# A change to a kernel

A Trainium2 kernel in raw Bass. Each change is traced through the code before it is run; then its result is given, and at the end why.

## The inputs

From the reference program:

~~~python
kernel_name = 'mk_perceiver_d1_seqx_r4_1a2707'
~~~

The reference program's inputs, by name, type and shape:

~~~text
x: float32 [4, 256, 256]
ctx_768: float32 [4, 4096, 192]
L0_xattn_wq: float32 [256, 256]
L0_xattn_bq: float32 [256]
L0_xattn_wk: float32 [256, 192]
L0_xattn_bk: float32 [256]
L0_xattn_wv: float32 [256, 192]
L0_xattn_bv: float32 [256]
L0_xattn_wo: float32 [256, 256]
L0_xattn_bo: float32 [256]
L0_attn_w_qkv: float32 [256, 768]
L0_attn_b_qkv: float32 [768]
L0_attn_w_out: float32 [256, 256]
L0_attn_b_out: float32 [256]
L0_ffn_Wr: float32 [256, 16]
L0_ffn_br: float32 [16]
L0_ffn_W1: float32 [16, 256, 1024]
L0_ffn_b1: float32 [16, 1024]
L0_ffn_W2: float32 [16, 1024, 256]
L0_ffn_b2: float32 [16, 256]
~~~

## The kernel

This version passes the check below. Parts that the changes do not touch are left out, as marked.

~~~python
from contextlib import ExitStack
import numpy as np
import concourse.bass as bass
from concourse import mybir
F32 = mybir.dt.float32
BF16 = mybir.dt.bfloat16
F32R = mybir.dt.float32r
U32 = mybir.dt.uint32
I32 = mybir.dt.int32
ACT = mybir.ActivationFunctionType
ALU = mybir.AluOpType
AX_X = mybir.AxisListType.X
P = 128
BATCH, SEQ, EMB = 4, 256, 256
KV, CTX = 4096, 192
HEADS, HD = 16, 16
TOK = BATCH * SEQ
# ... lines 18 to 24 stand in the diff
KT = KV // P
# ... lines 26 to 35 stand in the diff
HALF = 32
WIN = P + HALF
BANKS, HID, NSEL = 16, 1024, 2
HC = HID // P
SLOT_TILES = NSEL * TOK // P + BANKS - 1
LAST = GROUPS - 1
# ... lines 42 to 48 stand in the diff
EARLY_FROM = 12
S_BANKS = (0, 2)
M_BANKS = (4, 5, 6)
X_BANK, O_BANK = 6, 7
class Tally:
    def __init__(self, sem):
        self.sem, self.n = sem, 0
    def up(self):
        self.n += 1
        return self.sem
def side_jobs(n):
    jobs = []
# ... lines 61 to 74 stand in the diff
        jobs.append(("sum", g))
    if at == 10 and 0 <= g < LAST:
        jobs.append(("norm", g))
    b, hg = divmod(g, NG)
    if at == 18 and hg == NG - 1 and 0 <= b < BATCH - 1:
        jobs.append(("out", b))
    return jobs
S_JOBS = [("k", 0)]
for _n in range(-LEAD, STEPS):
    S_JOBS += ([("s", _n)] if _n >= 0 else []) + side_jobs(_n)
S_NO = {job: n for n, job in enumerate(S_JOBS)}
# ... lines 86 to 92 left out
def v_tiles(j):
    p, i = divmod(j, CH // P)
    return 8 * p + i, 8 * p + CH // P + i
def slot(chunk):
    return (chunk + SLOT_OFF) % SLOTS
# ... lines 98 to 116 left out
class Space:
    def __init__(self, nc, at):
        self.nc, self.at = nc, at
    def tile(self, name, shape, dt=F32):
        n = int(np.prod(shape))
        size = (n * (2 if dt == BF16 else 4) + 31) // 32 * 32
        v = self.nc.alloc_sbuf_tensor_at(name, [P, n], dt, offset=self.at)[:, :]
        self.at += size
        assert self.at <= self.nc.sbuf_usable_end, (name, self.at)
        if len(shape) == 2:
            v = v.rearrange("p (a b) -> p a b", a=shape[0])
        elif len(shape) == 3:
            v = v.rearrange("p (a b c) -> p a b c", a=shape[0], b=shape[1])
        return v
def build(nc, a, out, scratch):
    ctx = ExitStack()
    with ctx:
        def semaphore(name):
            return ctx.enter_context(nc.semaphore(name))
        def semaphores(*names):
            return [semaphore(n) for n in names]
        psum = ctx.enter_context(nc.psum_tensor("psum", [P, 8 * CH], F32))
        def bank(i, n=1):
            return psum[:, i * CH:(i + n) * CH]
        sp_all = Space(nc, (nc.sbuf_base + 31) // 32 * 32)
# ... lines 142 to 147 stand in the diff
        var = sp_all.tile("var", (TT,))
        sq = sp_all.tile("sq", (TT,))
        o_raw = sp_all.tile("o_raw", (SEQ,))
        o_norm = sp_all.tile("o_norm", (NG, SEQ))
        kept = sp_all.at
# ... lines 153 to 163 stand in the diff
        wts = [s1.tile(f"wts{i}", (GH * SEQ,)) for i in range(NW)]
# ... lines 165 to 172 stand in the diff
        orec = s1.tile("orec", (BT, GH))
        inverse = s1.tile("inverse", (SEQ,))
        bk = s1.tile("bk", (NG,))
        bq = s1.tile("bq", (KE,))
# ... lines 177 to 184 stand in the diff
        xn1 = Space(nc, wts_at - TT * EMB * 4).tile("xn1", (TT, EMB))
        s0 = Space(nc, wts_at)
        xT1 = s0.tile("xT1", (KE, TOK))
        qf = s0.tile("qf", (KE, TOK))
        s3 = Space(nc, kept)
# ... lines 190 to 203 left out
        before = s3.tile("before", (P,), BF16)
# ... lines 205 to 214 left out
        both = s3.tile("both", (TT, BANKS), BF16)
        earlier = s3.tile("earlier", (TT + 1, BANKS), BF16)
        routed = s3.at
        assert routed <= after_first
        s2 = Space(nc, after_first)
        xn2 = s2.tile("xn2", (TT, EMB))
        xT2 = s2.tile("xT2", (KE, TOK))
        wqkv = s2.tile("wqkv", (KE, 3 * EMB))
        wo2 = s2.tile("wo2", (NG, EMB))
# ... lines 224 to 236 stand in the diff
        wt2 = [s2.tile(f"wt2_{i}", (GH, WIN)) for i in range(3)]
        s2 = Space(nc, after_first - 4 * GH * P * 4)
        wTa = [s2.tile(f"wTa{i}", (GH * P,)) for i in range(2)]
        wTb = [s2.tile(f"wTb{i}", (GH * P,)) for i in range(2)]
# ... lines 241 to 270 left out
        yout = [s4.tile(f"yout{i}", (EMB,)) for i in range(YRING)]
        picked = s4.tile("picked", (2 * TT, EMB))
        dve_seq, pool_seq = semaphores("dve_seq", "pool_seq")
        ld_tok0, ld_tok1, ld_const, ld_wk, ld_wq, ld_w, ld_b, ld_c, ld_kones = semaphores(
# ... lines 275 to 287 stand in the diff
            "pe_lastnorm", "dve_lastnorm", "pe_lastout", "dve_lastx")
        x_free, act_ocopy2, pe_norm2, dve_omul2, dve_norm2, pe_out2 = semaphores(
            "x_free", "act_ocopy2", "pe_norm2", "dve_omul2", "dve_norm2", "pe_out2")
        dve_rows2, pe_early, dve_early, pool_vones2 = semaphores("dve_rows2", "pe_early", "dve_early", "pool_vones2")
        pe_half, dve_mask, pool_mask, pool_edge = semaphores("pe_half", "dve_mask", "pool_mask", "pool_edge")
        pe_s2, dve_s2, dve_nmax, act_w2, pe_ta, pe_tb, act_ta, act_tb, pe_v2 = semaphores(
            "pe_s2", "dve_s2", "dve_nmax", "act_w2", "pe_ta", "pe_tb", "act_ta", "act_tb", "pe_v2")
        dve_rows3, st_rows, pe_t3, act_t3, pe_lg, dve_sub, act_prob, dve_both = semaphores(
            "dve_rows3", "st_rows", "pe_t3", "act_t3", "pe_lg", "dve_sub", "act_prob", "dve_both")
        pool_none, pool_ones, pool_before = semaphores("pool_none", "pool_ones", "pool_before")
        pe_count, pe_rank, dve_owner, dve_atrow, pe_pair, dve_from, dve_to, dve_gate = semaphores(
# ... lines 299 to 301 left out
        pe_x, dve_xT, pe_up, act_h, dve_h, pe_y, dve_y = semaphores(
            "pe_x", "dve_xT", "pe_up", "act_h", "dve_h", "pe_y", "dve_y")
        st_y = [semaphore(f"st_y{i}") for i in range(YRING)]
        pe_gT, dve_gT, pe_b2, dve_b2, dve_out, st_o = semaphores(
# ... lines 306 to 312 stand in the diff
            return S_NO[job] + 1
        def s_bank(job, n=1):
# ... lines 315 to 359 stand in the diff
                    for j in range(BT):
# ... lines 361 to 372 stand in the diff
                bank_pair(job)
                e.wait_ge(dve_rows1, TT)
                for j in range(TT - BT):
                    t = e.transpose(s_bank(job, 2)[:, j * P:(j + 1) * P], xn1[:, BT + j, k * P:(k + 1) * P], identf)
                t.then_inc(pe_s, 1)
            def q_rest(m):
                job, n = ("q", m), (TOK - SEQ) // 2
                bank_pair(job)
                e.wait_ge(act_s, done(("turn1", 1)))
                for half in range(2):
                    for k in range(KE):
                        t = e.matmul(s_bank(job, 2)[:, half * CH:half * CH + n], wq[:, k, m * P:(m + 1) * P],
                                     xT1[:, k, SEQ + half * n:SEQ + (half + 1) * n], start=(k == 0), stop=(k == KE - 1))
                t.then_inc(pe_s, 1)
            def max_pair(m):
# ... lines 388 to 394 stand in the diff
                    e.wait_ge(ld_q[g % 3], q_landed(g))
                    e.wait_ge(pool_qzero, g + 1)
                if m == 0:
                    e.wait_ge(act_q, KE)
                    e.wait_ge(ld_kones, 32)
                if m:
                    e.wait_ge(dve_max, 2 * m - 1)
                for i in range(2):
                    e.matmul(bank(M_BANKS[(2 * m + i) % 3]), queries[g % 3][64 * i:64 * i + STK, hh, qt * P:(qt + 1) * P],
                             keys[64 * i:64 * i + STK, hh, slot(g * NCH + c)], start=True, stop=True).then_inc(pe_max, 1)
# ... lines 405 to 414 stand in the diff
                bank_pair(("s", n))
                if t == 0:
                    e.wait_ge(act_s, done(("neg", g)))
                c, at = slot(n // 4), n % 4 * P
# ... lines 419 to 423 left out
                m.then_inc(pe_s, 1)
            def weigh(n):
                g, t = divmod(n, KT)
                b, hg = divmod(g, NG)
# ... lines 428 to 432 left out
                if hg == 0 and t % 8 < CH // P:
                    e.wait_ge(act_s, done(("v", b, t // 8 * (CH // P) + t % 8)))
                e.wait_ge(act_s, done(("s", n)))
# ... lines 436 to 440 left out
            def sum_rows(g):
# ... lines 442 to 446 left out
                i.then_inc(pe_s, 1)
# ... lines 448 to 499 left out
            def turn_half(half, k, dst):
                e.wait_ge(dve_rows2, TT // 2 * (half + 1) if half else (BATCH - 1) * BT)
# ... lines 502 to 514 left out
            def early(j):
                dst = bank(M_BANKS[j % 2])
                if j == 0:
                    e.wait_ge(ld_b, 16 * 7)
                    e.wait_ge(dve_max, 2 * STEPS)
# ... lines 520 to 524 left out
                    i = turn_half(0, j, dst)
                elif j < 6:
                    i = qk_half(0, j - 2, dst)
                else:
# ... lines 529 to 536 stand in the diff
                if 0 <= n < STEPS:
                    scores(n)
                if n + LEAD < STEPS:
                    max_pair(n + LEAD)
# ... lines 541 to 551 left out
            e.wait_ge(act_ocopy, GROUPS)
            e.matmul(bank(X_BANK)[:, 0:SEQ], lsel, o_raw, start=True, stop=True).then_inc(pe_lastnorm, 1)
# ... lines 554 to 567 left out
            def softmax2(u):
                b, hg, qt = u // 8, (u // 2) % 4, u % 2
# ... lines 570 to 581 left out
            def turn2(u):
# ... lines 583 to 594 left out
                for j in range(GH):
                    i = e.matmul(bank(5)[lo:lo + HALF, j * P:(j + 1) * P], wt2[r][:, j, edge_at:edge_at + HALF],
                                 identf, start=True, stop=True)
                i.then_inc(pe_tb, 1)
            def weigh2(u):
                b, hg, qt = u // 8, (u // 2) % 4, u % 2
# ... lines 601 to 688 left out
            def up(j):
                e.wait_ge(ld_w12[j % RING], 48 * (j // RING + 1))
                e.wait_ge(dve_xT, j + 1)
                for hb in range(2):
                    if j > 1:
                        e.wait_ge((act_h, dve_h)[hb], j - 1)
                    for q in range(HC // 2):
                        hc = hb * (HC // 2) + q
                        for k in range(KE):
                            i = e.matmul(bank(2 * (j % 2) + hb)[:, q * P:(q + 1) * P],
                                         w1s[j % RING][:, k, hc * P:(hc + 1) * P], xTt[j % 2][:, k],
                                         start=(k == 0), stop=(k == KE - 1))
                    i.then_inc(pe_up, 1)
# ... lines 702 to 727 left out
            for i in range(TT):
                if i > 1:
                    e.wait_ge(dve_b2, i - 1)
                e.matmul(bank(2 + i % 2)[:, 0:EMB], gT[0:BANKS, i * P:(i + 1) * P], b2[0:BANKS],
# ... lines 732 to 760 stand in the diff
                    t, last = v_tiles(j)
                    if b:
                        e.wait_ge(pe_pv, (b * NG - 1) * KT + last + 1)
                    i = e.activation(
# ... lines 765 to 768 left out
                elif kind == "q":
                    n = (TOK - SEQ) // 2
                    i = e.activation(qf[:, job[1], SEQ:].rearrange("p (h t) -> p h t", h=2),
                                     s_bank(job, 2).rearrange("p (h t) -> p h t", h=2)[:, :, 0:n], ACT.Identity,
                                     bias=bq[:, job[1]:job[1] + 1])
# ... lines 774 to 780 stand in the diff
                    i = e.activation(sums, src[:, 0:BT * GH], ACT.Copy)
                elif kind == "norm":
                    if job[1]:
                        e.wait_ge(pool_omul, job[1])
# ... lines 785 to 789 left out
                i.then_inc(act_s, 1)
            def ocopy(g):
                e.wait_ge(pe_pv, (g + 1) * KT)
                if g:
                    e.wait_ge(pool_omul, g)
                e.activation(o_raw, bank(O_BANK)[:, 0:SEQ], ACT.Copy).then_inc(act_ocopy, 1)
            def ocopy2(n):
                e.wait_ge(pe_v2, 2 * n + 2)
                if n:
                    e.wait_ge(dve_omul2, n)
                else:
                    e.wait_ge(dve_lastnorm, 1)
                e.activation(o_raw, bank(O_BANK)[:, 0:SEQ], ACT.Copy).then_inc(act_ocopy2, 1)
# ... lines 803 to 815 stand in the diff
                if n > KT and n % KT == 1:
                    ocopy(n // KT - 1)
                for job in side_jobs(n):
                    empty(job)
# ... lines 820 to 828 left out
            def turned(u):
# ... lines 830 to 833 left out
                e.activation(wTa[u % 2], bank(4), ACT.Copy).then_inc(act_ta, 1)
# ... lines 835 to 837 left out
                e.activation(wTb[u % 2][lo:lo + HALF], bank(5)[lo:lo + HALF], ACT.Copy).then_inc(act_tb, 1)
            def turned3(b):
# ... lines 840 to 842 left out
                e.activation(xT3.rearrange("p k t -> p (k t)"), bank(X_BANK), ACT.Copy).then_inc(x_free, 1)
            def probs(part):
                sl = slice(part * TT // 2, (part + 1) * TT // 2)
                e.wait_ge(dve_sub, part + 1)
                e.activation(prob[:, sl], logit[:, sl], ACT.Exp).then_inc(act_prob, 1)
# ... lines 848 to 861 left out
            for j in range(SLOT_TILES):
# ... lines 863 to 865 left out
                for q in range(HC // 2):
                    i = e.activation(hid[j % 2][:, q], bank(2 * (j % 2))[:, q * P:(q + 1) * P], ACT.Relu,
                                     bias=b1s[j % RING][:, q:q + 1])
# ... lines 869 to 876 left out
        def _(e):
            own = Tally(dve_seq)
            def statistics(tiles):
                sl = slice(tiles[0], tiles[-1] + 1)
                for i in tiles:
                    e.bn_stats(stats[:, i], x[:, i]).then_inc(own.up(), 1)
                e.wait_ge(dve_seq, own.n)
                for i in tiles:
                    e.bn_aggr(mv[:, i], stats[:, i]).then_inc(own.up(), 1)
                e.wait_ge(dve_seq, own.n)
                e.tensor_scalar_add(var[:, sl], mv[:, sl, 1], EPS).then_inc(own.up(), 1)
            def root(tiles):
                sl = slice(tiles[0], tiles[-1] + 1)
                v, r, s = var[:, sl], rstd[:, sl], sq[:, sl]
                e.wait_ge(dve_seq, own.n)
                e.tensor_scalar(r.bitcast(I32), v.bitcast(I32), -0.5, ROOT_BITS, ALU.mult, ALU.add).then_inc(own.up(), 1)
                for _ in range(3):
                    e.wait_ge(dve_seq, own.n)
                    e.tensor_tensor(s, r, r, ALU.mult).then_inc(own.up(), 1)
                    e.wait_ge(dve_seq, own.n)
                    e.tensor_tensor(s, s, v, ALU.mult).then_inc(own.up(), 1)
                    e.wait_ge(dve_seq, own.n)
                    e.tensor_scalar(s, s, -0.5, 1.5, ALU.mult, ALU.add).then_inc(own.up(), 1)
                    e.wait_ge(dve_seq, own.n)
                    e.tensor_tensor(r, r, s, ALU.mult).then_inc(own.up(), 1)
            def apply(xn, tiles, done):
                e.wait_ge(dve_seq, own.n)
                for i in tiles:
                    e.tensor_scalar(xn[:, i], x[:, i], mv[:, i, 0:1], rstd[:, i:i + 1],
                                    ALU.subtract, ALU.mult).then_inc(done, 1)
            def max_one(m, i):
# ... lines 908 to 911 left out
                hq = (2 * i + hh) * 2 + qt
                e.wait_ge(pe_max, n + 1)
                e.reduce_max(part_max[g % 2][:, hq, c:c + 1], bank(M_BANKS[n % 3]), AX_X).then_inc(dve_max, 1)
            def max_end(g):
                e.wait_ge(dve_max, 2 * KT * (g + 1))
                e.tensor_reduce(neg_max, part_max[g % 2], AX_X, ALU.max, negate=True).then_inc(own.up(), 1)
# ... lines 918 to 927 stand in the diff
                if g:
                    e.wait_ge(pe_s, done(("norm", g - 1)))
                e.reciprocal(orec.rearrange("p t h -> p (t h)"), sums).then_inc(dve_orec, 1)
            def last_norm():
                e.wait_ge(pe_s, done(("out", BATCH - 2)))
                e.wait_ge(pe_lastnorm, 1)
                e.reciprocal(o_norm[:, NG - 1], bank(X_BANK)[:, 0:SEQ]).then_inc(x_free, 1)
                e.wait_ge(x_free, X_NO["norm"] + 1)
                e.tensor_tensor(o_norm[:, NG - 1], o_raw, o_norm[:, NG - 1], ALU.mult).then_inc(own.up(), 1)
                e.wait_ge(dve_seq, own.n)
                e.tensor_scalar_add(o_norm[:, NG - 1], o_norm[:, NG - 1], bv[:, NG - 1:NG]).then_inc(dve_lastnorm, 1)
            def norm2(n):
                b, hg = divmod(n, NG)
# ... lines 941 to 945 left out
                e.reciprocal(o_norm[:, hg], bank(X_BANK)[:, 0:SEQ]).then_inc(x_free, 1)
                e.wait_ge(x_free, X_NO["norm2", n] + 1)
                e.tensor_tensor(o_norm[:, hg], o_raw, o_norm[:, hg], ALU.mult).then_inc(dve_omul2, 1)
                e.wait_ge(dve_omul2, n + 1)
                e.tensor_scalar_add(o_norm[:, hg], o_norm[:, hg], bv2[:, hg:hg + 1]).then_inc(dve_norm2, 1)
            def add_out2(b):
                rows = x[:, b * BT:(b + 1) * BT]
                e.wait_ge(pool_bias, TT + (BATCH - 1) * BT)
                e.wait_ge(pe_out2, b + 1)
                e.tensor_tensor(rows, bank(X_BANK).rearrange("p (t c) -> p t c", t=BT), rows, ALU.add).then_inc(x_free, 1)
            def add_last(first, to):
                for qt in range(BT):
                    i = (BATCH - 1) * BT + qt
                    e.wait_ge(pool_bias, TT if first else 2 * TT)
                    e.wait_ge(pe_lastout, (0 if first else BT) + qt + 1)
                    e.tensor_tensor(x[:, i], bank(to[qt])[:, 0:EMB], x[:, i], ALU.add).then_inc(dve_lastx, 1)
            def turned_half(half, k, src, done):
                e.tensor_copy(xT2[:, k, half * CH:(half + 1) * CH], src).then_inc(done, 1)
            def qk_half(half, m, src, done):
                to = (q2 if m < KE else k2)[:, m % KE, half * CH:(half + 1) * CH]
                e.tensor_scalar(to, src, bqkv[:, m:m + 1], QSCALE if m < KE else 1.0, ALU.add, ALU.mult).then_inc(done, 1)
# ... lines 967 to 969 left out
            def early(j):
                src = bank(M_BANKS[j % 2])
# ... lines 972 to 992 left out
            for n in range(-LEAD, STEPS):
# ... lines 994 to 1001 left out
                if n == LAST * KT + 1:
                    first = range((BATCH - 1) * BT)
# ... lines 1004 to 1018 left out
            def softmax2(u):
                r, qt = u % 3, u % 2
                src = bank(2 * (u % 2), 2).rearrange("p (h w) -> p h w", h=GH)[:, :, 0:WIN]
# ... lines 1022 to 1038 left out
            def subtract(part):
                sl = slice(part * TT // 2, (part + 1) * TT // 2)
# ... lines 1041 to 1045 left out
            def choose(part):
                some, nt = range(part * TT // 2, (part + 1) * TT // 2), TT // 2
                sl = slice(some[0], some[-1] + 1)
# ... lines 1049 to 1130 left out
            src = tiles
            for n, d in enumerate((1, 2, 4, 8)):
# ... lines 1133 to 1136 left out
                src = dst
# ... lines 1138 to 1203 left out
            def result(j):
# ... lines 1205 to 1207 left out
                e.tensor_copy(yout[j % YRING], bank(4 + j % 2)[:, 0:EMB]).then_inc(dve_y, 1)
# ... lines 1209 to 1217 left out
            for i in range(TT):
                e.wait_ge(pe_b2, i + 1)
                e.tensor_tensor(x[:, i], bank(2 + i % 2)[:, 0:EMB], x[:, i], ALU.add).then_inc(dve_b2, 1)
# ... lines 1221 to 1225 left out
                        e.scalar_tensor_tensor(x[:, i], picked[:, c * TT + i], top8[:, i, c:c + 1], x[:, i],
                                               ALU.mult, ALU.add).then_inc(dve_out, 1)
                        e.wait_ge(dve_out, 2 * i + c + 1)
        @block.gpsimd
        def _(e):
# ... lines 1231 to 1252 stand in the diff
                    e.wait_ge(pe_s, done(("s", (g - 2) * KT - 1)))
                    e.wait_ge(pool_low, len([j for j in S_JOBS[:S_NO["s", (g - 2) * KT + 1] + 1] if j[0] == "k"]))
# ... lines 1255 to 1261 stand in the diff
                        i.then_inc(pool_qzero, 1)
                e.wait_ge(pool_seq, own.n)
                e.wait_ge(pool_qzero, g + 1)
            def norm(g):
                b, hg = divmod(g, NG)
                if b:
                    e.wait_ge(pe_s, done(("out", b - 1)))
                e.wait_ge(act_s, done(("norm", g)))
                e.tensor_tensor(o_norm[:, hg], o_raw, inverse, ALU.mult).then_inc(pool_omul, 1)
                e.wait_ge(pool_omul, g + 1)
                e.tensor_scalar_add(o_norm[:, hg], o_norm[:, hg], bv[:, hg:hg + 1]).then_inc(pool_norm, 1)
            def add_out(b):
                e.wait_ge(act_s, done(("out", b)))
                rows = x[:, b * BT:(b + 1) * BT]
                e.tensor_tensor(rows, rows, otmp, ALU.add).then_inc(pool_xadd, 1)
            def add_bias(tiles, bias):
                for i in tiles:
                    e.tensor_tensor(x[:, i], x[:, i], bias, ALU.add).then_inc(pool_bias, 1)
            e.memset(key_low.bitcast(F32), 1.0).then_inc(pool_ones1, 1)
# ... lines 1281 to 1288 stand in the diff
                for job in side_jobs(n):
# ... lines 1290 to 1296 stand in the diff
                        add_bias(range(TT), bo_bc)
                    elif job[0] == "norm":
                        norm(job[1])
                        if job[1] == 0:
# ... lines 1301 to 1305 left out
            e.wait_ge(pe_s, S_NO["s", LAST * KT])
            e.memset(vals2.rearrange("p t (h w) -> p t h w", w=VW)[:, :, :, HD], 1.0).then_inc(pool_vones2, 1)
            e.wait_ge(ld_b, 16 * 7)
            e.wait_ge(dve_rows2, (BATCH - 1) * BT)
# ... lines 1310 to 1325 left out
            def load_rows(j):
                if j >= XRING:
                    e.wait_ge(pe_x, j - XRING + 1)
                e.indirect_dma_start(xin[j % XRING], None, scratch["rows_x"],
                                     bass.IndirectOffsetOnAxis(ap=from_row[:, j:j + 1], axis=0)).then_inc(
# ... lines 1331 to 1340 left out
            for s in range(SLOT_TILES + 2):
                if s + 3 < SLOT_TILES:
                    load_rows(s + 3)
                if s >= 2:
# ... lines 1345 to 1379 stand in the diff
            e.dma_start(bq, a["bq"]).then_inc(ld_wq, 16)
# ... lines 1381 to 1393 stand in the diff
                        scatter_k(job[1])
                        b, at = divmod(job[1], NG * 2)
                        if at >= (NG - 1) * 2 and b + 1 < BATCH:
# ... lines 1397 to 1405 stand in the diff
                             (bv2, "b_v"), (wo2, "w_out")):
                e.dma_start(dst, a[src]).then_inc(ld_b, 16)
            e.wait_ge(pe_pv, STEPS)
            for dst, src in ((wr, "Wr"), (br, "br"), (b2[0:BANKS], "b2"), (bank_no, "bank_no"),
# ... lines 1410 to 1412 left out
                e.dma_start(dst, a[src]).then_inc(ld_c, 16)
            for part in range(2):
                sl = slice(part * TT // 2, (part + 1) * TT // 2)
                e.wait_ge(dve_rows3, (part + 1) * TT // 2)
                e.dma_start(scratch["rows_x"].rearrange("(p i) e -> p i e", i=TT)[:, sl], xn3[:, sl]).then_inc(st_rows, 16)
# ... lines 1418 to 1438 left out
            e.wait_ge(st_o, 16 * BATCH)
def layouts(i):
    f = np.float32
    def rows(w, k, p=P):
        return np.ascontiguousarray(w.reshape(k, p, -1).transpose(1, 0, 2))
    def by_head(w):
        w = w.reshape(NG, GH, HD, -1)
        o = np.zeros((NG, GH, 32, w.shape[-1]), f)
        o[:, :, :HD] = w
        return np.ascontiguousarray(o.reshape(NG, P, -1).transpose(1, 0, 2))
# ... lines 1449 to 1455 stand in the diff
    j = np.arange(WIN)[None, None, :]
    t = np.arange(2)[None, :, None]
    dist = np.abs(P * t + q - ((SEQ - WIN) * t + j))
# ... lines 1459 to 1469 stand in the diff
        "woT": by_head(i["L0_xattn_wo"].T),
        "bq": np.ascontiguousarray(by_pair(i["L0_xattn_bq"]).reshape(KE, P).T),
        "bk": np.ascontiguousarray(np.tile(by_pair(i["L0_xattn_bk"]).reshape(NG, 64).T, (2, 1))),
        "bv": by_head(i["L0_xattn_bv"])[:, :, 0].copy(),
# ... lines 1474 to 1514 left out
~~~

## The check

Each version is built for the chip and then run in the instruction-level simulator with its race detector on. The run must end, and the outputs must be finite and agree with the reference within bounds. A version can fail by a data race, a semaphore race, a deadlock, NaN or inf, wrong values, a read of memory that it has not written, or a refusal by the build. The simulator fills memory that was never written with NaN and refuses most reads of bytes that still belong to an earlier tile.

## Change 1, to the kernel above

~~~diff
--- before.py
+++ after.py
@@ -18,7 +18,7 @@
 TT = TOK // P
 BT = SEQ // P
 KE = EMB // P
-REST = CTX - P
+CB = CTX // 64
 GH = 4
 GROUPS = BATCH * HEADS // GH
 NG = HEADS // GH
@@ -26,10 +26,10 @@
 CH = 512
 NCH = KV // CH
 VW = HD + 1
-STK = 50
-K_AT, Q_AT = (0, HD, 2 * HD + 2), (0, HD, 2 * HD + 2)
+NEG, NP = 2 * HD, 3
+STK = 3 * HD + NP
+K_AT, Q_AT = (0, HD, NEG + NP), (0, HD, NEG + NP)
 K_PART, Q_PART = (0, 0, 1), (0, 1, 0)
-NEG = 2 * HD
 QSCALE = 1.0 / HD ** 0.5
 EPS = 1e-5
 ROOT_BITS = float(0x5F3759DF)
@@ -42,7 +42,7 @@
 UNITS = BATCH * NG * 2
 RING, XRING, YRING = 6, 5, 3
 STEPS = GROUPS * KT
-LEAD, K_LEAD = 40, 16
+LEAD, K_LEAD = 36, 16
 QUADS = GROUPS * NCH // 4
 SLOTS, SLOT_OFF = 18, 6
 NW = 4
@@ -61,14 +61,15 @@
     f, at = divmod(n + LEAD + K_LEAD, 4 * CH // P)
     if at == 0 and 1 <= f < QUADS:
         jobs.append(("k", f))
-    if -LEAD < n < -LEAD + 8 and n % 2:
-        jobs.append((("turn1", "q")[(n + LEAD) // 4], (n + LEAD) % 4 // 2))
+    k, at = divmod(n + 30, 4)
+    if at == 0 and 0 <= k < 4:
+        jobs.append((("turn1", "q")[k // 2], k % 2))
     b, at = divmod(n + KT, NG * KT)
-    j, even = divmod(at - (1 if b == 0 else 7), 2)
-    if b < BATCH and even == 0 and 0 <= j < KT // 2:
+    j, off = divmod(at - (1 if b == 0 else 7), 2 if b == 0 else 3)
+    if b < BATCH and off == 0 and 0 <= j < KT // 2:
         jobs.append(("v", b, j))
     g, at = divmod(n + KT, KT)
-    if at == KT - 4 and 0 <= g < GROUPS:
+    if at == KT - 3 and 0 <= g < GROUPS:
         jobs.append(("neg", g))
     g, at = divmod(n - KT, KT)
     if at == 4 and 0 <= g < LAST:
@@ -142,6 +143,7 @@
         x = sp_all.tile("x", (TT, EMB))
         identf = sp_all.tile("identf", (P,))
         lsel = sp_all.tile("lsel", (P,))
+        identb = sp_all.tile("identb", (P,), BF16)
         stats = sp_all.tile("stats", (TT, 6))
         mv = sp_all.tile("mv", (TT, 2))
         rstd = sp_all.tile("rstd", (TT,))
@@ -153,11 +155,10 @@
         s1 = Space(nc, kept)
         keys = s1.tile("keys", (2, SLOTS, CH), F32R)
         after_first = kept + (SLOTS + NCH) * CH * 4
-        ctx_in = s1.tile("ctx_in", (KV,))
-        ctx_rest = s1.tile("ctx_rest", (KV // 2,))
-        key_f = s1.tile("key_f", (2, CH))
+        ctx_in = s1.tile("ctx_in", (CB, KV // 2))
         key_high = s1.tile("key_high", (2, CH), F32R)
         key_low = s1.tile("key_low", (2, CH), F32R)
+        key_f = key_low.bitcast(F32)
         after_k = s1.at
         vals = s1.tile("vals", (KT, HEADS * VW))
         wts_at = s1.at
@@ -165,8 +166,8 @@
         queries = [s1.tile(f"queries{i}", (2, SEQ), F32R) for i in range(3)]
         query_high = s1.tile("query_high", (KE, TOK), F32R)
         query_low = s1.tile("query_low", (KE, TOK), F32R)
-        wk = s1.tile("wk", (2, EMB))
-        wv = s1.tile("wv", (2, EMB))
+        wk = s1.tile("wk", (CB, EMB))
+        wv = s1.tile("wv", (CB, EMB))
         wq_at = s1.at
         wq = s1.tile("wq", (KE, EMB))
         sums = s1.tile("sums", (BT * GH,))
@@ -177,8 +178,8 @@
         bo_bc = s1.tile("bo_bc", (EMB,))
         part_max = [s1.tile(f"part_max{i}", (GH * 2, NCH)) for i in range(2)]
         neg_max = s1.tile("neg_max", (GH * 2,))
-        neg_high = s1.tile("neg_high", (GH * 2,), F32R)
-        neg_parts = s1.tile("neg_parts", (GH * 2, 2))
+        neg_rest = s1.tile("neg_rest", (GH * 2,))
+        neg_parts = s1.tile("neg_parts", (GH * 2, NP), BF16)
         wo = s1.tile("wo", (NG, EMB))
         bv = s1.tile("bv", (NG,))
         otmp = Space(nc, wq_at).tile("otmp", (BT, EMB))
@@ -224,13 +225,15 @@
         bqkv = s2.tile("bqkv", (2 * KE,))
         bv2 = s2.tile("bv2", (NG,))
         bo2 = s2.tile("bo2", (EMB,))
-        wmask = s2.tile("wmask", (2, WIN))
-        hmask = s2.tile("hmask", (P // HD,))
         q2 = s2.tile("q2", (KE, TOK))
         k2 = s2.tile("k2", (KE, TOK))
         vals2 = s2.tile("vals2", (TT, HEADS * VW))
         assert s2.at <= after_k, (s2.at, after_k)
         s2 = Space(nc, s2.at)
+        s2_low = Space(nc, max(routed, kept + NCH * CH * 4))
+        wmask = s2_low.tile("wmask", (2, WIN))
+        hmask = s2_low.tile("hmask", (P // HD,))
+        assert s2_low.at <= kept + SLOTS * CH * 4
         qm = s2.tile("qm", (HEADS, TOK))
         biased = [s2.tile(f"biased{i}", (GH, WIN)) for i in range(3)]
         nmax = [s2.tile(f"nmax{i}", (GH,)) for i in range(3)]
@@ -275,13 +278,15 @@
             "ld_tok0", "ld_tok1", "ld_const", "ld_wk", "ld_wq", "ld_w", "ld_b", "ld_c", "ld_kones")
         ld_ctx = [semaphore(f"ld_ctx{c}") for c in range(NCH // 2)]
         ld_k = [semaphore(f"ld_k{i}") for i in range(4)]
+        ld_first, pe_first, act_first, pool_firsth, pool_firstl, pool_identb = semaphores(
+            "ld_first", "pe_first", "act_first", "pool_firsth", "pool_firstl", "pool_identb")
         ld_q = [semaphore(f"ld_q{i}") for i in range(3)]
         dve_ozero, dve_rows1, pe_turn1, act_turn1, pe_q, act_q, pool_qh, pool_q, pool_bias = semaphores(
             "dve_ozero", "dve_rows1", "pe_turn1", "act_turn1", "pe_q", "act_q", "pool_qh", "pool_q",
             "pool_bias")
         pool_ones1, pool_vones, pool_qzero = semaphores("pool_ones1", "pool_vones", "pool_qzero")
         pe_s, act_s, pool_high, pool_low = semaphores("pe_s", "act_s", "pool_high", "pool_low")
-        pe_max, dve_max, dve_negh, dve_negp = semaphores("pe_max", "dve_max", "dve_negh", "dve_negp")
+        pe_max, dve_max, dve_negp = semaphores("pe_max", "dve_max", "dve_negp")
         pe_pv, act_ocopy, dve_orec, pool_omul, pool_norm, pool_xadd = semaphores(
             "pe_pv", "act_ocopy", "dve_orec", "pool_omul", "pool_norm", "pool_xadd")
         pe_lastnorm, dve_lastnorm, pe_lastout, dve_lastx = semaphores(
@@ -306,7 +311,7 @@
             "pe_gT", "dve_gT", "pe_b2", "dve_b2", "dve_out", "st_o")
         ld_y = [semaphore(f"ld_y{b}") for b in range(BATCH)]
         def k_landed(f):
-            return 16 * 12 * (f // 4 + 1)
+            return 16 * 12 * (f // 4 + 1) - (16 * 6 if f % 4 == 0 else 0)
         def q_landed(g):
             return 16 * 6 * (g // 3 + 1)
         def done(job):
@@ -315,45 +320,53 @@
             return bank(S_BANKS[S_NO[job] % 2], n)
         def y_stored(i, upto):
             return 16 * len(range(i, upto, YRING))
+        def load_q(e, g):
+            b, hg = divmod(g, NG)
+            if g > 2:
+                e.wait_ge(pe_s, done(("s", (g - 2) * KT - 1)))
+            e.wait_ge(pool_q, KE + 1 if b else hg // 2 + 1)
+            for s in range(3):
+                for i in range(2):
+                    at = hg % 2 * 64 + i * 32
+                    src = (query_high, query_low)[Q_PART[s]][at:at + 32, hg // 2, b * SEQ:(b + 1) * SEQ]
+                    e.dma_start(queries[g % 3][64 * i + Q_AT[s]:64 * i + Q_AT[s] + HD].bitcast(F32),
+                                src.bitcast(F32)).then_inc(ld_q[g % 3], 16)
         block = ctx.enter_context(nc.Block())
         @block.tensor
         def _(e):
             def bank_pair(job):
                 if S_NO[job] > 1:
                     e.wait_ge(act_s, S_NO[job] - 1)
-            def keys_of(f):
+            def keys_of(f, part=None):
                 g, c = f // 2, f % 2 * 4
-                bank_pair(("k", f))
-                for i in range(2):
-                    e.wait_ge(ld_ctx[c // 2 + i], 32 * (g // NG + 1))
-                w = wk[:, :, g % NG * 64:(g % NG + 1) * 64]
-                for odd in range(2):
-                    for i in range(2):
-                        at = (c + 2 * i + odd) * CH
-                        e.matmul(bank(S_BANKS[S_NO["k", f] % 2] + odd)[64 * i:64 * i + 64], w[:, 0], ctx_in[:, at:at + CH],
-                                 start=True, stop=False)
-                for i in range(2):
-                    for odd in range(2):
-                        at = (c // 2 + i) * CH
-                        t = e.matmul(bank(S_BANKS[S_NO["k", f] % 2] + odd)[64 * i:64 * i + 64],
-                                     w[64 * odd:64 * odd + REST, 1], ctx_rest[64 * odd:64 * odd + REST, at:at + CH],
-                                     start=False, stop=True)
-                t.then_inc(pe_s, 1)
+                if part is None:
+                    bank_pair(("k", f))
+                pairs = range(2) if part is None else (part,)
+                for i in pairs:
+                    e.wait_ge(ld_ctx[c // 2 + i], 16 * (g // NG + 1))
+                for r in range(CB):
+                    for i in pairs:
+                        for odd in range(2):
+                            rows, at = slice(64 * odd, 64 * odd + 64), (c // 2 + i) * CH
+                            t = e.matmul(bank(S_BANKS[S_NO["k", f] % 2] + odd)[64 * i:64 * i + 64],
+                                         wk[rows, r, g % NG * 64:g % NG * 64 + 64], ctx_in[rows, r, at:at + CH],
+                                         start=(r == 0), stop=(r == CB - 1))
+                t.then_inc(pe_first if part == 0 else pe_s, 1)
             def values_of(b, j):
                 bank_pair(("v", b, j))
                 if b == 0 and j == 0:
                     e.wait_ge(ld_w, 16 * 5)
                 p = j // (CH // P)
-                e.wait_ge(ld_ctx[p], 32 * (b + 1))
+                e.wait_ge(ld_ctx[p], 16 * (b + 1))
                 first = S_BANKS[S_NO["v", b, j] % 2]
-                for odd, t in enumerate(v_tiles(j)):
-                    e.matmul(bank(first + odd)[:, 0:EMB], ctx_in[:, t * P:(t + 1) * P], wv[:, 0], start=True, stop=False)
                 at = p * CH + j % (CH // P) * P
-                for odd in range(2):
-                    m = e.matmul(bank(first + odd)[:, 0:EMB], ctx_rest[64 * odd:64 * odd + REST, at:at + P],
-                                 wv[64 * odd:64 * odd + REST, 1], start=False, stop=True)
+                for r in range(CB):
+                    for odd in range(2):
+                        rows = slice(64 * odd, 64 * odd + 64)
+                        m = e.matmul(bank(first + odd)[:, 0:EMB], ctx_in[rows, r, at:at + P], wv[rows, r],
+                                     start=(r == 0), stop=(r == CB - 1))
                 m.then_inc(pe_s, 1)
-            def first_queries():
+            def first_rows():
                 e.wait_ge(ld_const, 16)
                 e.wait_ge(dve_rows1, BT)
                 for k in range(KE):
@@ -361,12 +374,13 @@
                         t = e.transpose(bank(M_BANKS[0])[:, (k * BT + j) * P:(k * BT + j + 1) * P],
                                         xn1[:, j, k * P:(k + 1) * P], identf)
                 t.then_inc(pe_turn1, 1)
-                e.wait_ge(ld_wq, 32)
-                e.wait_ge(act_turn1, 1)
-                for m in range(KE):
-                    for k in range(KE):
-                        t = e.matmul(bank(M_BANKS[1])[:, m * SEQ:(m + 1) * SEQ], wq[:, k, m * P:(m + 1) * P],
-                                     xT1[:, k, 0:SEQ], start=(k == 0), stop=(k == KE - 1))
+            def first_queries(m):
+                if m == 0:
+                    e.wait_ge(ld_wq, 32)
+                    e.wait_ge(act_turn1, 1)
+                for k in range(KE):
+                    t = e.matmul(bank(M_BANKS[1 + m])[:, 0:SEQ], wq[:, k, m * P:(m + 1) * P],
+                                 xT1[:, k, 0:SEQ], start=(k == 0), stop=(k == KE - 1))
                 t.then_inc(pe_q, 1)
             def turn_rows(k):
                 job = ("turn1", k)
@@ -388,7 +402,9 @@
                 g, u = divmod(m, KT)
                 c, j = divmod(u, GH)
                 hh, qt = divmod(j, 2)
-                if u % 16 == 0:
+                if m == 0:
+                    e.wait_ge(ld_first, 16 * 6)
+                elif m == 8 or m % 16 == 0:
                     f = m // 16
                     e.wait_ge(ld_k[f % 4], k_landed(f))
                 if u == 0:
@@ -405,10 +421,12 @@
             def neg_rows(g):
                 bank_pair(("neg", g))
                 e.wait_ge(dve_negp, g + 1)
+                if g == 0:
+                    e.wait_ge(pool_identb, 1)
                 for hq in range(GH * 2):
                     i, at = divmod(hq, GH)
-                    t = e.matmul(s_bank(("neg", g))[64 * i + NEG:64 * i + NEG + 2, at * P:(at + 1) * P],
-                                 neg_parts[:, hq], identf, start=True, stop=True)
+                    t = e.matmul(s_bank(("neg", g))[64 * i + NEG:64 * i + NEG + NP, at * P:(at + 1) * P],
+                                 neg_parts[:, hq], identb, start=True, stop=True)
                 t.then_inc(pe_s, 1)
             def scores(n):
                 g, t = divmod(n, KT)
@@ -529,8 +547,11 @@
                     i = v_tile2(j - 6, dst)
                 i.then_inc(pe_early, 1)
             e.wait_ge(ld_wk, 32)
-            first_queries()
-            keys_of(0)
+            keys_of(0, 0)
+            first_rows()
+            first_queries(0)
+            keys_of(0, 1)
+            first_queries(1)
             done_early = 0
             for n in range(-LEAD, STEPS + 2):
                 jobs = side_jobs(n) if n < STEPS else []
@@ -732,29 +753,35 @@
                          start=True, stop=True).then_inc(pe_b2, 1)
         @block.scalar
         def _(e):
-            def first_queries():
+            def first_rows():
                 e.wait_ge(pe_turn1, 1)
                 e.activation(xT1[:, :, 0:SEQ], bank(M_BANKS[0]).rearrange("p (k t) -> p k t", k=KE), ACT.Copy).then_inc(
                     act_turn1, 1)
-                e.wait_ge(pe_q, 1)
-                for m in range(KE):
-                    e.activation(qf[:, m, 0:SEQ], bank(M_BANKS[1])[:, m * SEQ:(m + 1) * SEQ], ACT.Identity,
-                                 bias=bq[:, m:m + 1]).then_inc(act_q, 1)
+            def first_queries(m):
+                e.wait_ge(pe_q, m + 1)
+                e.activation(qf[:, m, 0:SEQ], bank(M_BANKS[1 + m])[:, 0:SEQ], ACT.Identity,
+                             bias=bq[:, m:m + 1]).then_inc(act_q, 1)
+            def first_keys(part):
+                rows = slice(64 * part, 64 * part + 64)
+                e.wait_ge((pe_first, pe_s)[part], 1)
+                e.activation(key_f[rows].rearrange("p c k -> p (c k)"), s_bank(("k", 0), 2)[rows], ACT.Identity,
+                             bias=bk[rows, 0:1]).then_inc((act_first, act_s)[part], 1)
             def empty(job):
                 kind, src = job[0], s_bank(job)
                 e.wait_ge(pe_s, done(job))
                 if kind == "s":
                     n = job[1]
                     if n == 0:
-                        e.wait_ge(pool_q, 2)
+                        e.wait_ge(pool_q, KE + 1)
                     if n >= NW:
                         e.wait_ge(pe_pv, n - NW + 1)
                     i = e.activation(wts[n % NW], s_bank(job, 2), ACT.Exp, scale=QSCALE)
                 elif kind == "k":
                     f = job[1]
                     hg = f // 2 % NG
-                    if f:
-                        e.wait_ge(pool_low, f)
+                    if f == 1:
+                        e.wait_ge(ld_first, 16 * 6)
+                    e.wait_ge(ld_k[(f - 1) % 4], k_landed(f - 1))
                     i = e.activation(key_f.rearrange("p c k -> p (c k)"), s_bank(job, 2), ACT.Identity, bias=bk[:, hg:hg + 1])
                 elif kind == "v":
                     b, j = job[1:]
@@ -774,7 +801,7 @@
                 elif kind == "neg":
                     q = queries[job[1] % 3]
                     for at in (NEG, 64 + NEG):
-                        i = e.activation(q[at:at + 2].rearrange("p h t -> p (h t)"), src[at:at + 2], ACT.Copy)
+                        i = e.activation(q[at:at + NP].rearrange("p h t -> p (h t)"), src[at:at + NP], ACT.Copy)
                 elif kind == "sum":
                     if job[1]:
                         e.wait_ge(dve_orec, job[1])
@@ -803,13 +830,17 @@
             for dst, src in ((wk, "wkT"), (bk, "bk")):
                 e.dma_start(dst, a[src]).then_inc(ld_wk, 16)
             for p in range(NCH // 2):
-                two, one = slice(2 * p * CH, 2 * (p + 1) * CH), slice(p * CH, (p + 1) * CH)
-                e.dma_start(ctx_in[:, two], a["ctxT"][0, :, two]).then_inc(ld_ctx[p], 16)
-                e.dma_start(ctx_rest[:, one], a["ctx_rest"][0, :, one]).then_inc(ld_ctx[p], 16)
+                sl = slice(p * CH, (p + 1) * CH)
+                e.dma_start(ctx_in[:, :, sl], a["ctxT"][0, :, :, sl]).then_inc(ld_ctx[p], 16)
+            e.wait_ge(ld_wk, 32)
+            e.wait_ge(ld_kones, 32)
+            first_keys(0)
+            first_rows()
             e.wait_ge(ld_wq, 32)
-            first_queries()
-            e.wait_ge(ld_wk, 32)
-            empty(("k", 0))
+            first_queries(0)
+            load_q(e, 0)
+            first_keys(1)
+            first_queries(1)
             for n in range(-LEAD, STEPS):
                 if n >= 0:
                     empty(("s", n))
@@ -918,10 +949,13 @@
                 if g:
                     e.wait_ge(pe_s, done(("neg", g - 1)))
                 e.wait_ge(dve_seq, own.n)
-                e.tensor_copy(neg_high, neg_max).then_inc(dve_negh, 1)
-                e.wait_ge(dve_negh, g + 1)
-                e.tensor_copy(neg_parts[:, :, 0], neg_high.bitcast(F32)).then_inc(own.up(), 1)
-                e.tensor_tensor(neg_parts[:, :, 1], neg_max, neg_high.bitcast(F32), ALU.subtract).then_inc(dve_negp, 1)
+                e.tensor_copy(neg_parts[:, :, 0], neg_max).then_inc(own.up(), 1)
+                e.wait_ge(dve_seq, own.n)
+                e.tensor_tensor(neg_rest, neg_max, neg_parts[:, :, 0], ALU.subtract).then_inc(own.up(), 1)
+                e.wait_ge(dve_seq, own.n)
+                e.tensor_copy(neg_parts[:, :, 1], neg_rest).then_inc(own.up(), 1)
+                e.wait_ge(dve_seq, own.n)
+                e.tensor_tensor(neg_parts[:, :, 2], neg_rest, neg_parts[:, :, 1], ALU.subtract).then_inc(dve_negp, 1)
                 e.wait_ge(dve_negp, g + 1)
             def reciprocals(g):
                 e.wait_ge(act_s, done(("sum", g)))
@@ -1231,22 +1265,21 @@
             own = Tally(pool_seq)
             def split_keys(f):
                 e.wait_ge(act_s, done(("k", f)))
-                if f:
-                    e.wait_ge(ld_k[(f - 1) % 4], k_landed(f - 1))
+                e.wait_ge(ld_k[(f - 1) % 4], k_landed(f - 1))
                 e.tensor_copy(key_high, key_f).then_inc(pool_high, 1)
                 e.wait_ge(pool_high, f + 1)
-                if f == 0:
-                    e.wait_ge(ld_kones, 32)
                 e.tensor_tensor(key_low, key_f, key_high.bitcast(F32), ALU.subtract).then_inc(pool_low, 1)
-            def split_queries(part):
-                sl = slice(0, SEQ) if part == 0 else slice(SEQ, TOK)
-                if part:
-                    e.wait_ge(act_s, done(("q", KE - 1)))
-                else:
-                    e.wait_ge(act_q, KE)
-                e.tensor_copy(query_high[:, :, sl], qf[:, :, sl]).then_inc(pool_qh, 1)
-                e.wait_ge(pool_qh, part + 1)
-                e.tensor_tensor(query_low[:, :, sl], qf[:, :, sl], query_high[:, :, sl].bitcast(F32),
+            def split_first(part):
+                rows = slice(64 * part, 64 * part + 64)
+                high, low = ((pool_firsth, pool_firstl), (pool_high, pool_low))[part]
+                e.wait_ge((act_first, act_s)[part], 1)
+                e.tensor_copy(key_high[rows], key_f[rows]).then_inc(high, 1)
+                e.wait_ge(high, 1)
+                e.tensor_tensor(key_low[rows], key_f[rows], key_high[rows].bitcast(F32), ALU.subtract).then_inc(low, 1)
+            def split_queries(m, sl, n):
+                e.tensor_copy(query_high[:, m, sl], qf[:, m, sl]).then_inc(pool_qh, 1)
+                e.wait_ge(pool_qh, n + 1)
+                e.tensor_tensor(query_low[:, m, sl], qf[:, m, sl], query_high[:, m, sl].bitcast(F32),
                                 ALU.subtract).then_inc(pool_q, 1)
             def clear_neg(g):
                 if g > 2:
@@ -1255,7 +1288,7 @@
                     e.wait_ge(pool_norm, g - 3)
                     e.wait_ge(pool_xadd, (g - 3) // NG)
                 for at in (NEG, 64 + NEG):
-                    i = e.memset(queries[g % 3][at:at + 2].bitcast(F32), 0.0)
+                    i = e.memset(queries[g % 3][at:at + NP].bitcast(F32), 0.0)
                     if at == NEG:
                         i.then_inc(own.up(), 1)
                     else:
@@ -1281,8 +1314,14 @@
             e.wait_ge(pool_ones1, 1)
             for g in range(3):
                 clear_neg(g)
-            split_queries(0)
-            split_keys(0)
+            e.wait_ge(ld_const, 16)
+            e.tensor_copy(identb, identf).then_inc(pool_identb, 1)
+            split_first(0)
+            e.wait_ge(act_q, 1)
+            split_queries(0, slice(0, SEQ), 0)
+            split_first(1)
+            e.wait_ge(act_q, KE)
+            split_queries(1, slice(0, SEQ), 1)
             ones_in = vals.rearrange("p t (h w) -> p t h w", w=VW)[:, :, :, HD]
             e.memset(ones_in[:, 0:KT - TT], 1.0).then_inc(pool_vones, 1)
             for n in range(-LEAD, STEPS):
@@ -1290,7 +1329,8 @@
                     if job[0] == "k":
                         split_keys(job[1])
                     elif job == ("q", KE - 1):
-                        split_queries(1)
+                        e.wait_ge(act_s, done(("q", KE - 1)))
+                        split_queries(slice(0, KE), slice(SEQ, TOK), KE)
                         e.memset(ones_in[:, KT - TT:], 1.0).then_inc(pool_vones, 1)
                         e.wait_ge(ld_w, 16 * 5)
                         e.wait_ge(dve_rows1, TT)
@@ -1345,35 +1385,25 @@
                     store_rows(s - 2)
         @block.sync
         def _(e):
-            def load_q(g):
-                b, hg = divmod(g, NG)
-                if g > 2:
-                    e.wait_ge(pe_s, done(("s", (g - 2) * KT - 1)))
-                e.wait_ge(pool_q, 2 if b else 1)
-                for s in range(3):
-                    for i in range(2):
-                        at = hg % 2 * 64 + i * 32
-                        src = (query_high, query_low)[Q_PART[s]][at:at + 32, hg // 2, b * SEQ:(b + 1) * SEQ]
-                        e.dma_start(queries[g % 3][64 * i + Q_AT[s]:64 * i + Q_AT[s] + HD].bitcast(F32),
-                                    src.bitcast(F32)).then_inc(ld_q[g % 3], 16)
+            def scatter_pair(f, c, part, landed):
+                to = slot(4 * f + 2 * c)
+                for i in range(2):
+                    src = (key_high, key_low)[part][64 * c + 32 * i:64 * c + 32 * i + 32]
+                    for s in range(3):
+                        if K_PART[s] == part:
+                            at = 64 * i + K_AT[s]
+                            e.dma_start(keys[at:at + HD, :, to:to + 2].bitcast(F32), src.bitcast(F32)).then_inc(landed, 16)
             def scatter_k(f):
                 if 4 * f + 4 > SLOTS:
                     e.wait_ge(pe_s, done(("s", (4 * f + 4 - SLOTS) * (CH // P) - 1)))
                 for part in range(2):
                     e.wait_ge((pool_high, pool_low)[part], f + 1)
                     for c in range(2):
-                        to = slot(4 * f + 2 * c)
-                        for i in range(2):
-                            src = (key_high, key_low)[part][64 * c + 32 * i:64 * c + 32 * i + 32]
-                            for s in range(3):
-                                if K_PART[s] == part:
-                                    at = 64 * i + K_AT[s]
-                                    e.dma_start(keys[at:at + HD, :, to:to + 2].bitcast(F32), src.bitcast(F32)).then_inc(ld_k[f % 4], 16)
+                        scatter_pair(f, c, part, ld_k[f % 4])
             def load_ctx(b, p):
-                two, one = slice(2 * p * CH, 2 * (p + 1) * CH), slice(p * CH, (p + 1) * CH)
+                sl = slice(p * CH, (p + 1) * CH)
                 e.wait_ge(pe_s, done(("k", (NG * b - 1) * 2 + p // 2)))
-                e.dma_start(ctx_in[:, two], a["ctxT"][b, :, two]).then_inc(ld_ctx[p], 16)
-                e.dma_start(ctx_rest[:, one], a["ctx_rest"][b, :, one]).then_inc(ld_ctx[p], 16)
+                e.dma_start(ctx_in[:, :, sl], a["ctxT"][b, :, :, sl]).then_inc(ld_ctx[p], 16)
             e.dma_start(x[:, 0:BT], a["x"][:, 0:BT]).then_inc(ld_tok0, 16)
             e.dma_start(identf, a["identf"]).then_inc(ld_const, 16)
             e.dma_start(wq, a["wqT"]).then_inc(ld_wq, 16)
@@ -1381,13 +1411,17 @@
             e.dma_start(x[:, BT:], a["x"][:, BT:]).then_inc(ld_tok1, 16)
             e.wait_ge(pool_ones1, 1)
             for at in (NEG, 64 + NEG):
-                e.dma_start(keys[at:at + 2].rearrange("r h s k -> r (h s k)").bitcast(F32),
-                            key_low[0:2 * SLOTS].bitcast(F32)).then_inc(ld_kones, 16)
+                e.dma_start(keys[at:at + NP].rearrange("r h s k -> r (h s k)").bitcast(F32),
+                            key_low[0:NP * SLOTS].bitcast(F32)).then_inc(ld_kones, 16)
+            for part in range(2):
+                e.wait_ge((pool_firsth, pool_firstl)[part], 1)
+                scatter_pair(0, 0, part, ld_first)
             for dst, src in ((wv, "wvT"), (lsel, "lsel"), (wo, "woT"), (bv, "bv"), (bo_bc, "bo")):
                 e.dma_start(dst, a[src]).then_inc(ld_w, 16)
-            load_q(0)
-            scatter_k(0)
-            load_q(1)
+            for part in range(2):
+                e.wait_ge((pool_high, pool_low)[part], 1)
+                scatter_pair(0, 1, part, ld_k[0])
+            load_q(e, 1)
             for n in range(-LEAD, STEPS):
                 for job in side_jobs(n - 2):
                     if job[0] == "k":
@@ -1397,9 +1431,9 @@
                             for i in range(2):
                                 load_ctx(b + 1, at % 2 * 2 + i)
                     elif job == ("q", KE - 1):
-                        load_q(2)
+                        load_q(e, 2)
                 if n >= 0 and n % KT == 1 and 3 <= n // KT + 2 < GROUPS:
-                    load_q(n // KT + 2)
+                    load_q(e, n // KT + 2)
             e.wait_ge(pe_s, S_NO["s", LAST * KT])
             e.wait_ge(pe_max, 2 * STEPS)
             for dst, src in ((wqkv, "w_qkv"), (bqkv, "b_qk"), (bo2, "b_out"), (hmask, "hmask"), (wmask, "wmask"),
@@ -1449,7 +1483,7 @@
     def by_pair(w):
         return np.ascontiguousarray(w.reshape(NG, 2, 2, HD, -1).swapaxes(2, 3)).reshape(w.shape)
     def of_ctx(w):
-        return np.ascontiguousarray(np.stack([w[:P], np.concatenate([w[P:], w[P:]])], axis=1))
+        return np.ascontiguousarray(np.tile(w.reshape(CB, 64, -1).transpose(1, 0, 2), (2, 1, 1)))
     def spread(v):
         return np.ascontiguousarray(np.broadcast_to(v, (P,) + v.shape))
     q = np.arange(P)[:, None, None]
@@ -1459,11 +1493,10 @@
     p = np.arange(P)
     bqkv = i["L0_attn_b_qkv"]
     ctx = i["ctx_768"].transpose(0, 2, 1)
-    rest = ctx[:, P:].reshape(BATCH, REST, NCH // 2, 2, CH)
+    halves = ctx.reshape(BATCH, CB, 64, NCH // 2, 2, CH).transpose(0, 4, 2, 1, 3, 5)
     return {
         "x": rows(i["x"].reshape(TOK, EMB), TT),
-        "ctxT": np.ascontiguousarray(ctx[:, :P]),
-        "ctx_rest": np.ascontiguousarray(rest.transpose(0, 3, 1, 2, 4)).reshape(BATCH, P, KV // 2),
+        "ctxT": np.ascontiguousarray(halves).reshape(BATCH, P, CB, KV // 2),
         "wqT": rows(by_pair(i["L0_xattn_wq"]).T, KE),
         "wkT": of_ctx(by_pair(i["L0_xattn_wk"]).T),
         "wvT": of_ctx(i["L0_xattn_wv"].T),
~~~

### Trace

1. Hunks in order.
- Constants: `CB`=3, `NEG`=32, `NP`=3, `STK`=51, `K_AT`=`Q_AT`=(0,16,35), `LEAD`=36.
- `side_jobs`: new steps for turn1, q, v, neg.
- New bf16 `identb`. `ctx_in` becomes (3,2048), `ctx_rest` goes, `key_f` aliases `key_low`, `wk`/`wv` become (3,256), `neg_parts` becomes bf16 (8,3), `neg_rest` is new.
- `wmask`, `hmask` move to `s2_low`.
- Six new semaphores; `dve_negh` goes; `k_landed` drops 96 on `ld_k[0]`; `load_q` is shared.
- PE: `keys_of`/`values_of` use K=64 row halves; the prologue is split; `max_pair` waits change; `neg_rows` runs in bf16.
- ACT: `first_keys`, new "k" waits, one DMA per `ld_ctx[p]`, `load_q(e, 0)`.
- DVE: three-part split of `neg_max`.
- Pool: `split_first`, `split_queries` per m, in-place `key_low`.
- SP: `scatter_pair`, three ones rows. Layouts are redone.

2. Row map. The keys and queries stack is rows 0-15, 16-31, 32-34 (ones or neg) and 35-50, and 64+51=115 stays under 128. The ones DMA reads `key_low[0:54]`, 54×1024 elements, into 3×(2·18·512)=55296. The two counts agree. `clear_neg` zeroes rows 32-34 and 96-98. `ld_ctx[p]` now gets 16 per batch, matching `16*(b+1)`. `halves` puts chunk 2p+odd on partitions 64·odd onward at column p·512, the order the old `at = (c + 2*i + odd)*CH` used.

3. PSUM in `keys_of`. Row tile `odd` writes bank first+odd, so the two row tiles write different banks. The i=0 and i=1 groups sit on partitions 0-63 and 64-127, which are different quadrants, and each starts at r=0. The Trainium skill, "PSUM — Partial Sum Buffer", states that `first_mm` clears bits only in the quadrants written and that different quadrants of one bank may be accessed together. ACT `first_keys(0)` reads banks 0-1 at rows 0-63 while `keys_of(0, 1)` writes rows 64-127, so the quadrants are disjoint. Prologue banks are 4 (turn), 5 and 6 (q). `max_pair(0)` writes banks 4 and 5 after `act_q >= KE`, which follows ACT's reads of all three.

4. Job order with LEAD=36.
- k f falls at n=16f−52: k1 −36, k2 −20, k3 −4, k4 12.
- turn1 falls at −30 and −26, q at −22 and −18.
- v(0,j) falls at −31+2j, j=0..15, ending at −1.
- neg g falls at 32g−3. `max_pair(32g+31)` is issued at 32g−5, two steps earlier.
- For b≥1, at=7+3j runs to 52, so n=128b−25+3j. Step `weigh(128b+t)` needs j=t//8·4+t%8 where t%8 < 4. For t=24..27 that is j=12..15, at n offsets 11, 14, 17, 20, each before t. For t=16..19 the offsets are −1..8, also in time.
- ACT's wait for j=15 is `pe_pv >= (4b−1)·32+31+1` = 128b, reached before offset 20.

5. Can the later v jobs meet a reloaded `ctx_in`? The load for batch b+1 waits on k job 8(b+1)−2+p//2, at n=128b+44 and 128b+60. The v jobs of batch b with p=0,1 end at 128b−4, and all end at 128b+20. For b=0 the waits are k6 (n=44) and k7 (n=60), after −1. PE's `pe_s` on the k job follows those matmuls, which closes it. The first v of batch b+1 is at 128b+103, after SP issues the loads.

6. `k_landed`. `ld_k[0]` gets 6 DMAs (96) from `scatter_pair(0, 1, ...)`, so k_landed(0)=192−96=96, k_landed(4)=288, k_landed(1)=192. Each equals the full sum of the DMAs issued to that point. The next increments of `ld_k[0]` come from `scatter_k(4)`, behind `pool_high >= 5` and so behind ACT's k4. `max_pair(8)` (c=2) needs chunks 2-3 and waits 96. ACT's k1 waits for 96 as well. PE reaches m=8 at n=−28, long before k4. No ambiguity arises.

7. Is the alias `key_f`=`key_low` ordered?
- The first write, `first_keys(0)`, follows `ld_kones >= 32`, so it follows the ones DMAs and the Pool memset of all 128 rows.
- `first_keys(1)` comes later on ACT's stream, behind the same wait.
- k1 waits on `ld_first` 96 and `ld_k[0]` 96, which cover both scatter reads. Those DMAs follow `pool_firstl` and `pool_low`.
- Later f waits `k_landed(f-1)`, which implies `pool_low >= f`, so the removed wait is replaced.
- The Pool's `key_high` overwrite for f=1 follows `act_s` of k1, hence `ld_first`.
- The subtract is exactly in place and follows `pool_high`.

8. Is that alias legal by dtype? `key_low` is allocated F32R, and the Pool writes it as F32R. ACT now writes it through an F32 bitcast. The printed memset and DMAs write F32R tiles through the same kind of bitcast. No matmul reads `key_low` directly; the bytes reach PE through DMA into `keys`. The Trainium skill does not say whether the back end restricts this write, so the question stays open at low weight.

9. Prologue cycle check.
- PE: keys(0,0), rows, q0, keys(0,1), q1.
- ACT: first_keys(0), rows, q0, `load_q` (needs `pool_q >= 1`), first_keys(1), q1.
- Pool: split_first(0) (needs `act_first`), `act_q >= 1`, then `pool_q`=1, split_first(1) (needs `act_s >= 1`), `act_q >= 2`.
- ACT's `load_q` wait is met before the Pool needs `act_s`. `ld_kones` needs only `pool_ones1`.
- SP stalls on `pool_firsth` with `wq`, `bq`, `identf` and `x` already issued.
- `pool_q`: g=0,1 need 1, g=2,3 need 2, b≥1 needs 3. `load_q(e, 2)` is satisfied. ACT's s0 wait of 3 is met after q1 at n=−18.
- No cycle forms.

10. `bias=bq` in ACT follows `ld_wq >= 32`, and `bias=bk[rows]` follows `ld_wk`. `identb` is written after `ld_const` and read after `pool_identb`. The neg matmul has both operands in bf16, M=3, and its output starts at partition 32 or 96, as before. Each DVE step in `max_end` after the first has a `dve_seq` wait. `neg_rest` reuse is closed by the final `dve_negp` wait, and `neg_parts` by the wait on neg g−1. Three bf16 parts carry about 24 bits, and the residual is common to a whole softmax row.

11. Where do `wmask` and `hmask` land? They start at or above kept+8 slots and end at or below kept+18 slots, so they sit in `keys` h=0, slots 8-17. Their DMA follows `pe_s >= S_NO["s", 480]` and `pe_max >= 1024`. The last group reads chunks 120-127, and slot=(126..133)%18=0..7, below the masks. Slots 8-17 are last read by group 14, whose scores precede ("s",480). The wait covers every job before that one, so the overwrite is ordered. Most of the phase-3 tiles below `routed`, and most of the phase-4 tiles, are defined in left-out lines.

12. Space. `ctx_in`+`ctx_rest` took 24576 bytes and `ctx_in` still takes 24576. `key_f` frees 4096, `wk`/`wv` add 2048 and `identb` adds 256, so s1 shrinks. `after_k` drops by 4096 relative to `kept`, giving 73728+24576+8192=106496. s2 starts at 26·2048=53248, which leaves 53248 bytes. Usage: xn2 8192, xT2 8192, wqkv 6144, wo2 4096, bqkv 32, bv2 32, bo2 1024, q2 8192, k2 8192, vals2 8704, total 52800. The assert holds with 448 spare. s2 also shrinks by the masks' 1312 bytes.

13. The shifted layout places `qm` lower, over `key_low`, `vals` and onward, starting 448 bytes below `after_k`. Its writers are in left-out lines. `xn1` (8192 bytes below `wts_at`) still covers `vals` tiles from 24 up. ACT first writes tile 24 in v(0,12) at n=−7, after the turn jobs at −30 and −26. `xT1`/`qf` alias `wts`, guarded by `pool_q >= 3` at s0. Whether DVE's order of later statistics against `max_one` stalls the turn job is set in left-out lines, and the turn jobs only moved later relative to the loop start.

14. Weighing. No printed line gives a certain fault. Counts, slots and the space assert all agree. The riskiest new access is ACT overwriting `key_low` through `key_f` while scatter DMAs read it, closed by `e.wait_ge(ld_first, 16 * 6)` and `e.wait_ge(ld_k[(f - 1) % 4], k_landed(f - 1))`. The remaining risks are a bank-level conflict report on banks 0-1 in the prologue and a dtype refusal on the alias. The forecast is a pass.

Verdict before the run: it passes the check (chance of passing: 70 in 100).

### Result

The version failed with a data race.

~~~text
RaceCondition: Serialization hazard (Pool instruction with Q7 core 0 reading SBUF partitions 64-79 then Pool instruction with Q7 core 4 reading SBUF partitions 64-79): the earlier instruction is Pool instruction #19 and engine Pool is only synchronized with Pool instructions through #18 when the current instruction issues; two Q7 cores both reading, or both writing, the same 16 SBUF partitions at the same time can corrupt data and hang the Pool engine (seen on trn2 hardware). Make the Pool engine wait for the earlier instruction's completion before it issues the current one.
Earlier instruction:
I-16805 :  PL TensorTensor wait:S[pool_high]>=1 out=[dt.float32r@key_low_63_set+65536:[[1024, 64], [1, 1024]]] in=[dt.float32@key_low_63_set+65536:[[1024, 64], [1, 1024]], dt.float32@key_high_62_set+65536:[[1024, 64], [1, 1024]]] op=AluOpType.subtract  update:S[pool_low]++1
Current instruction:
I-16807 :  PL TensorCopy wait:S[act_q]>=2 out=[dt.float32r@query_high_72_set+1024:[[2048, 128], [1, 256]]] in=[dt.float32@qf_93_set+1024:[[2048, 128], [1, 256]]]  update:S[pool_qh]++1
~~~

## Trying a fix

Pool #19 in the message is the subtract of `split_first(1)`, on `key_low[64:128]`. Its operand starts at partition 64, so Q7 core 0 serves 64-79. The current instruction is the `tensor_copy` of `split_queries(1, ...)` on 128 partitions, where core 4 serves 64-79. Between them stands only `e.wait_ge(act_q, KE)`, and nothing in ACT's `first_queries(1)` depends on #19. `split_first(1)` waits for its own copy, #18, but never for its subtract. The change set this off by splitting the first keys by half. `split_first(0)` starts at partition 0, so its cores match the full-width ones. The copy of `split_first(1)` is already ordered after `split_queries(0, ...)` through `pool_q`, ACT's `load_q(e, 0)` and `act_s`. A repair can supply a completion wait on `pool_low` before the copy. Directly after `split_first(1)` is the one place that needs it.

~~~diff
--- before.py
+++ after.py
@@ -1321,4 +1321,5 @@
             split_queries(0, slice(0, SEQ), 0)
             split_first(1)
+            e.wait_ge(pool_low, 1)
             e.wait_ge(act_q, KE)
             split_queries(1, slice(0, SEQ), 1)
~~~

The subtract of `split_first(1)` is the only `pool_low` increment before the new wait, so the count of 1 means that it has completed, and the full-width copy follows it. The next increment comes from `split_keys(1)`, later on the same engine, so no semaphore race or cycle arises. The later printed Pool work is full-width or behind the waits in `clear_neg`. The remaining risk is a second fault past the prologue, in the moved jobs, the aliases or left-out lines. Chance of passing: 76 in 100.

The patched version passed the check.

The run confirms that the wait on `pool_low` closes the reported hazard, and the check found no second fault behind it; the patched version was not run on a chip. The patch is a cure: the subtract now completes before the full-width copy issues. It gives up only the overlap of those two instructions and keeps all of the change. The printed code shows no other place to mend.

## Why change 1 failed

The rule that decides the case comes from the message: two Pool instructions with no wait or explicit drain between them that implies the first one's completion must not have different Q7 cores both reading, or both writing, the same 16 partitions, even in different tensors. In the original kernel the key split ran on all 128 partitions, so each partition kept one core. The Trainium skill, "GPSIMD Engine Reference", agrees that consecutive Pool instructions are no barrier between cores. The message reports corruption and hangs on trn2.

The trace in hindsight. No step compared the partition ranges of the new partial-partition Pool instructions with those of their neighbours. Step 7 closed the subtract with "The subtract is exactly in place and follows `pool_high`", which checks only its predecessor. Step 9 listed "split_first(1) (needs `act_s >= 1`), `act_q >= 2`" and tested that pair for cycles alone. Neither asked whether Pool instructions on different tensors need an order.

The printed `clear_neg`, whose memsets start at 32 and 96, ends with waits on its own completions, a visible hint.

Step 14's "No printed line gives a certain fault" is false. Step 11 has one wrong detail: group 14 is the last reader of slots 10-17, while slots 8 and 9 are last read by group 13 (chunks 110 and 111), which leaves its conclusion unchanged. The risks named in step 14, banks 0-1 and the dtype alias, stand in the patched version and did not stop the check.

To carry over. When a change gives a Pool instruction a different start partition, compare it with the Pool instructions before and after it that no completion wait separates from it. Where both read, or both write, the same partitions but start at different ones, look for a wait or an explicit drain that implies the earlier one's completion, directly or through another engine, even if the tensors differ.
